# A change to a kernel

A Trainium2 kernel in raw Bass. Each change is traced through the code before it is run; then its result is given, and at the end why.

## The inputs

From the reference program:

~~~python
kernel_name = 'mk_decoder_preln_d1_seqx_r8_0a733c'
~~~

The reference program's inputs, by name, type and shape:

~~~text
x: float32 [32, 64, 512]
ctx_4096: float32 [32, 64, 512]
pos_BxS2: int32 [32, 64]
mask_BxSxS2_ik0: int32 [32, 64, 64]
L0_attn_w_q: float32 [512, 512]
L0_attn_w_k: float32 [512, 512]
L0_attn_w_v: float32 [512, 512]
L0_attn_w_o: float32 [512, 512]
L0_xattn_Wq: float32 [512, 4096]
L0_xattn_Wk: float32 [512, 1024]
L0_xattn_Wv: float32 [512, 1024]
L0_xattn_Wo: float32 [4096, 512]
L0_ffn_gate: float32 [8, 16]
L0_ffn_kernel: float32 [512, 512]
L0_ffn_bias: float32 [512]
L0_ffn_lora_A: float32 [16, 32, 512]
L0_ffn_lora_B: float32 [16, 512, 32]
L0_ffn_lora_A_shared: float32 [32, 512]
L0_ffn_lora_B_shared: float32 [512, 32]
~~~

## The kernel

This version passes the check below. Parts that the changes do not touch are left out, as marked.

~~~python
import numpy as np
import concourse.bass as bass
from concourse import mybir
F32 = mybir.dt.float32
F32R = mybir.dt.float32r
I32 = mybir.dt.int32
ALU = mybir.AluOpType
ACT = mybir.ActivationFunctionType
AX = mybir.AxisListType
P = 128
BATCH, SEQ, HIDDEN = 32, 64, 512
TOKENS = BATCH * SEQ
TILES = TOKENS // P
BLOCK = 512
NB = TOKENS // BLOCK
TPB = BLOCK // P
KC = HIDDEN // P
# ... lines 18 to 22 left out
H2, KVH, D2 = 32, 8, 128
# ... lines 24 to 31 left out
def need(engine, semaphore, value):
    if not isinstance(value, int) or value > 0:
        engine.wait_ge(semaphore, value)
# ... lines 35 to 38 left out
def product3(nc, out, chunks, before=lambda c: None):
# ... lines 40 to 60 left out
    def sb(self, name, shape, dt=F32):
        return self.stack.enter_context(self.nc.sbuf_tensor(self.prefix + name, shape, dt))
    def ps(self, name, shape=(P, 512)):
        return self.stack.enter_context(self.nc.psum_tensor(self.prefix + name, list(shape), F32))
    def sem(self, name):
        return self.stack.enter_context(self.nc.semaphore(self.prefix + name))
# ... lines 67 to 93 left out
def norm_and_values(nc, stack_type, norm1, xt_hi, xt_lo, v1, ident, wv_dram):
    with stack_type() as stack:
# ... lines 96 to 103 left out
        w_in, w_hi, w_ready = m.sem("w_in"), m.sem("w_hi"), m.sem("w_ready")
# ... lines 105 to 141 left out
        def _(dve):
# ... lines 143 to 147 left out
            def body(n, u):
# ... lines 149 to 152 left out
                nc.vector.tensor_tensor(t_lo[u][:, :, :], ps_t[u][:, :].rearrange("p (c n) -> p c n", c=KC),
                                        t_hi[u][:, :, :], ALU.subtract).then_inc(tile_lo, 1)
                if isinstance(n, int) and n == 0:
                    dve.wait_ge(w_hi, 1)
                    nc.vector.tensor_tensor(wv_lo[:, :, :], wv_raw[:, :, :], wv_hi[:, :, :], ALU.subtract).then_inc(w_ready, 1)
# ... lines 158 to 182 left out
def self_attention(nc, stack_type, x, norm2, xt_hi, xt_lo, v1, ident, wq_dram, wk_dram, wo_dram, heads_dram):
    with stack_type() as stack:
        m = Memory(nc, stack, "p3_")
        SCALE = 1.0 / float(np.sqrt(np.float32(D1)))
        ITS = G1 * NB
        UNITS, UB = 4, BLOCK // SEQ // 4
        UNITS_ALL = ITS * UNITS
        BB = BLOCK // SEQ
        raw = {w: m.sb(f"raw_{w}", [P, KC, P]) for w in "qk"}
        w_hi = {w: m.sb(f"w{w}_hi", [P, KC, P], F32R) for w in "qk"}
        w_lo = {w: m.sb(f"w{w}_lo", [P, KC, P], F32R) for w in "qk"}
# ... lines 194 to 211 left out
        raw_in = {w: m.sem(f"raw_in_{w}") for w in "qko"}
        part_hi = {w: m.sem(f"part_hi_{w}") for w in "qko"}
        ready = {w: m.sem(f"ready_{w}") for w in "qko"}
# ... lines 215 to 217 left out
        s_done, s_max, s_shifted = m.sem("s_done"), m.sem("s_max"), m.sem("s_shifted")
# ... lines 219 to 226 left out
        def _(sp):
            sp.dma_start(heads[:, :], heads_dram).then_inc(heads_in, 16)
            for g in range(G1):
                need(sp, ready["q"], g)
                sp.dma_start(raw["q"][:, :, :], wq_dram[:, :, g * P:(g + 1) * P]).then_inc(raw_in["q"], 16)
                need(sp, ready["k"], g)
                sp.dma_start(raw["k"][:, :, :], wk_dram[:, :, g * P:(g + 1) * P]).then_inc(raw_in["k"], 16)
                need(sp, ready["o"], g)
                sp.dma_start(wo_raw[:, :], wo_dram[g * P:(g + 1) * P, :]).then_inc(raw_in["o"], 16)
        def split_hi(act, w, g, after, count):
# ... lines 237 to 239 left out
            nc.scalar.activation(dst, src, ACT.Copy).then_inc(part_hi[w], 1)
        def split_lo(dve, w, g):
# ... lines 242 to 246 left out
            sub.then_inc(ready[w], 1)
        @block.tensor
        def _(pe):
# ... lines 250 to 255 left out
            def scores(n):
                it, u = n // UNITS, n % UNITS
                need(pe, q_spread, it + 1)
                need(pe, k_spread, it + 1)
                need(pe, s_shifted, n - 1)
                for r in range(UB):
                    b = u * UB + r
                    mm = nc.tensor.matmul(ps_s[n % 2][:, r * KSETS * SEQ:(r + 1) * KSETS * SEQ],
                                          q_x[it % 2][:, b, :, :].rearrange("p e q -> p (e q)"),
                                          k_x[it % 2][:, b, :, :].rearrange("p j k -> p (j k)"), start=True, stop=True)
                mm.then_inc(s_done, 1)
            def turn(n):
                need(pe, p_norm, n + 1)
                need(pe, pt_copied, n)
                for i in range(UB * KSETS // 2):
                    tr = nc.tensor.transpose(ps_p[:, i * P:(i + 1) * P], pn[n % 2][:, 2 * i:2 * i + 2, :].rearrange("p j k -> p (j k)"),
                                             ident[:, :])
                tr.then_inc(p_turned, 1)
            def mix(n):
                it, u = n // UNITS, n % UNITS
                need(pe, pt_copied, n + 1)
                if u == 0:
                    need(pe, v_ready, it + 1)
                    need(pe, out_lo, it)
                for r in range(UB):
                    b = u * UB + r
                    for c in range(HPG1 // 2):
                        half, e = c % (KSETS // 2), c // (KSETS // 2)
                        mm = nc.tensor.matmul(ps_o[c * 2 * D1:(c + 1) * 2 * D1, b * SEQ:(b + 1) * SEQ], v_x[it % 2][:, b, c, :],
                                              pt[n % 2][:, r * KSETS // 2 + half, e * SEQ:(e + 1) * SEQ], start=True, stop=True)
                mm.then_inc(pv_done, 1)
            def output(it, pair):
                need(pe, out_lo, it + 1)
                need(pe, ready["o"], group_of(it) + 1)
                need(pe, y_added, it * 2 + pair)
                for t in (2 * pair, 2 * pair + 1):
                    product3(nc, ps_y[:, t % 2, :], [(o_hi[:, t * P:(t + 1) * P], o_lo[:, t * P:(t + 1) * P],
                                                      wo_hi[:, :], wo_lo[:, :])]).then_inc(y_done, 1)
# ... lines 294 to 317 left out
        def _(act):
# ... lines 319 to 332 left out
            def exponentials(n):
                need(act, s_shifted, n + 1)
                need(act, p_norm, n - 1)
                nc.scalar.activation(p[n % 2][:, :, :], s[n % 2][:, :, :], ACT.Exp, scale=SCALE).then_inc(p_exp, 1)
            def copy_turned(n):
                need(act, p_turned, n + 1)
                need(act, pv_done, n - 1)
                nc.scalar.activation(pt[n % 2].rearrange("p i q -> p (i q)"), ps_p[:, :], ACT.Copy).then_inc(pt_copied, 1)
            def outputs_hi(it):
                need(act, pv_done, (it + 1) * UNITS)
                need(act, y_done, it * TPB)
                nc.scalar.activation(o_hi[:, :], ps_o[:, :], ACT.Copy).then_inc(out_hi, 1)
# ... lines 345 to 372 left out
        def _(dve):
            def shift(n):
                sc = ps_s[n % 2][:, :].rearrange("p (j k) -> p j k", k=SEQ)
                need(dve, s_done, n + 1)
                nc.vector.tensor_reduce(mx[n % 2][:, :], sc, AX.X, ALU.max).then_inc(s_max, 1)
                need(dve, s_max, n + 1)
                need(dve, p_exp, n - 1)
                nc.vector.tensor_tensor(s[n % 2][:, :, :], sc, mx[n % 2][:, :].unsqueeze(2).broadcast_to([P, UB * KSETS, SEQ]),
                                        ALU.subtract).then_inc(s_shifted, 1)
            def invert(n):
                need(dve, p_exp, n + 1)
                nc.vector.tensor_reduce(total[n % 2][:, :], p[n % 2][:, :, :], AX.X, ALU.add).then_inc(p_sum, 1)
                need(dve, p_sum, n + 1)
                need(dve, p_norm, n - 1)
                nc.vector.reciprocal(inv[n % 2][:, :], total[n % 2][:, :]).then_inc(p_inv, 1)
            def outputs_lo(it):
                need(dve, out_hi, it + 1)
                nc.vector.tensor_tensor(o_lo[:, :], ps_o[:, :], o_hi[:, :], ALU.subtract).then_inc(out_lo, 1)
# ... lines 391 to 399 left out
            def add(it, pair):
                first = block_of(it) * TPB + 2 * pair
                need(dve, y_done, it * TPB + 2 * pair + 2)
                need(dve, y_added, it * 2 + pair)
                xs = x[:, first:first + 2, :]
                nc.vector.tensor_tensor(xs, ps_y[:, :, :], xs, ALU.add).then_inc(y_added, 1)
                if group_of(it) == G1 - 1:
                    need(dve, y_added, it * 2 + pair + 1)
                    for t in range(2):
                        norm2.collect(nc, first + t)
# ... lines 410 to 441 left out
        def _(pool):
            def normalise_p(n):
                need(pool, p_inv, n + 1)
                need(pool, p_turned, n - 1)
                nc.gpsimd.tensor_tensor(pn[n % 2][:, :, :], p[n % 2][:, :, :], inv[n % 2][:, :].unsqueeze(2).broadcast_to([P, UB * KSETS, SEQ]),
                                        ALU.mult).then_inc(p_norm, 1)
# ... lines 448 to 455 left out
def keys_and_values(nc, stack_type, x, norm1, ident, x_dram, ident_dram, pos_dram, table_dram, ctx_dram, wk_dram, wv_dram,
                    k_scr, v_scr, cos_scr, sin_scr):
    with stack_type() as stack:
        m = Memory(nc, stack, "p1_")
        NKV = KVH * D2
# ... lines 461 to 464 left out
        raw = {w: m.sb(f"raw_{w}", [P, KC, NKV]) for w in "kv"}
        w_hi = {w: m.sb(f"w{w}_hi", [P, KC, NKV], F32R) for w in "kv"}
        w_lo = {w: m.sb(f"w{w}_lo", [P, KC, NKV], F32R) for w in "kv"}
        c_raw = [raw["k"][:, :, 0:BLOCK]] + [raw["v"][:, :, 0:BLOCK]] * (NB - 1)
        c_hi, c_lo = ([m.sb(f"c_{part}{i}", [P, KC, BLOCK], F32R) for i in range(2)] for part in ("hi", "lo"))
        ra, rb = m.sb("ra", [P, BLOCK]), m.sb("rb", [P, BLOCK])
# ... lines 471 to 482 left out
        part_hi, ready = {w: m.sem(f"part_hi_{w}") for w in "kv"}, {w: m.sem(f"ready_{w}") for w in "kv"}
# ... lines 484 to 492 left out
        def _(sp):
            for c in range(KC):
                sp.dma_start(c_raw[0][:, c, :], ctx_dram[:, c, 0:BLOCK]).then_inc(c_in0[c], 16)
                sp.dma_start(raw["v"][:, c, 0:BLOCK], wv_dram[:, c, 0:BLOCK]).then_inc(v_raw_in[c], 16)
            sp.dma_start(ident[:, :], ident_dram).then_inc(id_in, 16)
            for c in range(KC):
                sp.dma_start(raw["v"][:, c, BLOCK:NKV], wv_dram[:, c, BLOCK:NKV]).then_inc(v_raw_in[KC + c], 16)
            sp.wait_ge(c_ready, KC)
            for i in range(KVH):
                sp.dma_start(raw["k"][:, :, i * D2:(i + 1) * D2], wk_dram[:, :, i * D2:(i + 1) * D2]).then_inc(k_raw_in[i // 2], 16)
            def load_tokens(t):
                sp.dma_start(x[:, t, :], x_dram[:, t, :]).then_inc(x_in[t // KVH], 16)
            def store_tables(i):
                out, table = ((cos_scr, cos_t), (sin_scr, sin_t))[i % 2]
                cols = slice(i // 2 * BLOCK, (i // 2 + 1) * BLOCK)
                sp.dma_start(out[:, cols], table[:, cols]).then_inc(tables_out, 16)
# ... lines 509 to 511 left out
            def store_values(b, i):
                need(sp, v_copied, b * KVH + i + 1)
                t, g0 = i % TPB, (i // TPB) * (KVH // NH)
                sp.dma_start(v_scr[g0:g0 + KVH // NH, ds(b, 1), :, t, :].rearrange("g b p d -> p (g b) d"),
                             v_out[i % 2][:, :].rearrange("p (g d) -> p g d", d=D2)).then_inc(v_stored[i % 2], 16)
            def first():
# ... lines 518 to 524 left out
            def load_context(b):
                need(sp, c_ready, b * KC)
                sp.wait_ge(ready["v"], NH * KC)
                sp.dma_start(c_raw[b], ctx_dram[:, :, ds(b * BLOCK, BLOCK)]).then_inc(c_in, 16)
# ... lines 529 to 538 left out
            blocks(first, body)
# ... lines 540 to 544 left out
        def _(pool):
# ... lines 546 to 549 left out
            def body(b):
                for i in range(KVH):
# ... lines 552 to 554 left out
                    nc.gpsimd.tensor_tensor(k_out[i % 2][:, :], ra[:, :], rb[:, :], ALU.add).then_inc(k_added, 1)
            blocks(lambda: body(0), body)
        @block.scalar
        def _(act):
            def context_hi(b, c):
                nc.scalar.activation(c_hi[b % 2][:, c, :], c_raw[b][:, c, :], ACT.Copy).then_inc(c_part, 1)
            def value_weights_hi(n):
                h, c = n // KC, n % KC
                act.wait_ge(v_raw_in[n], 16)
                cols = slice(h * BLOCK, (h + 1) * BLOCK)
                nc.scalar.activation(w_hi["v"][:, c, cols], raw["v"][:, c, cols], ACT.Copy).then_inc(part_hi["v"], 1)
            def key_weights_hi(i):
                act.wait_ge(k_raw_in[i // 2], 32)
                cols = slice(i * D2, (i + 1) * D2)
                nc.scalar.activation(w_hi["k"][:, :, cols], raw["k"][:, :, cols], ACT.Copy).then_inc(part_hi["k"], 1)
            def copy_values(b, i):
                need(act, v_done, b * KVH + i + 1)
                need(act, v_stored[i % 2], (b * (KVH // 2) + i // 2) * 16)
                nc.scalar.activation(v_out[i % 2][:, :], ps_v[i % 2][:, :], ACT.Copy).then_inc(v_copied, 1)
            def first():
# ... lines 575 to 583 left out
                for n in range(2 * NB):
                    act.wait_ge(row_turned, n + 1)
                    dst = (cos_t, sin_t)[n % 2]
                    nc.scalar.activation(dst[:, (n // 2) * BLOCK:(n // 2 + 1) * BLOCK], ps_r[n % 2][:, :], ACT.Copy).then_inc(row_copied, 1)
# ... lines 588 to 599 left out
            blocks(first, body)
        @block.vector
        def _(dve):
            def context_lo(b, c):
                need(dve, c_part, b * KC + c + 1)
                nc.vector.tensor_tensor(c_lo[b % 2][:, c, :], c_raw[b][:, c, :], c_hi[b % 2][:, c, :], ALU.subtract).then_inc(c_ready, 1)
            def value_weights_lo(n):
                h, c = n // KC, n % KC
                dve.wait_ge(part_hi["v"], n + 1)
                cols = slice(h * BLOCK, (h + 1) * BLOCK)
                nc.vector.tensor_tensor(w_lo["v"][:, c, cols], raw["v"][:, c, cols], w_hi["v"][:, c, cols], ALU.subtract).then_inc(ready["v"], 1)
            def key_weights_lo(i):
                dve.wait_ge(part_hi["k"], i + 1)
                cols = slice(i * D2, (i + 1) * D2)
                nc.vector.tensor_tensor(w_lo["k"][:, :, cols], raw["k"][:, :, cols], w_hi["k"][:, :, cols], ALU.subtract).then_inc(ready["k"], 1)
            def rotate(b, i):
                n = b * KVH + i
                need(dve, k_done, n + 1)
                need(dve, k_added, n)
                rotate_terms(nc, ps_k[i % 2], cos_t[:, ds(b * BLOCK, BLOCK)], sin_t[:, ds(b * BLOCK, BLOCK)], ra, rb).then_inc(k_terms, 1)
            def first():
# ... lines 621 to 628 left out
                for i in range(KVH):
                    rotate(0, i)
                    if i < KC:
                        context_lo(1, i)
            def body(b):
                for i in range(KVH):
                    rotate(b, i)
# ... lines 636 to 642 left out
            blocks(first, body)
        @block.tensor
        def _(pe):
            def keys(b, i, before=lambda c: None):
                need(pe, k_terms, b * KVH + i - 1)
                cols = slice(i * D2, (i + 1) * D2)
                product3(nc, ps_k[i % 2][:, :], [(w_hi["k"][:, c, cols], w_lo["k"][:, c, cols], c_hi[b % 2][:, c, :], c_lo[b % 2][:, c, :])
                                                 for c in range(KC)], before).then_inc(k_done, 1)
            def values(b, i, before=lambda c: None):
                need(pe, v_copied, b * KVH + i - 1)
                t, h = i % TPB, i // TPB
                tile, cols = slice(t * P, (t + 1) * P), slice(h * BLOCK, (h + 1) * BLOCK)
                product3(nc, ps_v[i % 2][:, :], [(c_hi[b % 2][:, c, tile], c_lo[b % 2][:, c, tile], w_hi["v"][:, c, cols], w_lo["v"][:, c, cols])
                                                 for c in range(KC)], before).then_inc(v_done, 1)
            def weights_and_context(c):
                pe.wait_ge(c_ready, c + 1)
                pe.wait_ge(ready["v"], c + 1)
            def first():
                values(0, 0, weights_and_context)
                for i in range(1, KVH):
                    if i == TPB:
                        pe.wait_ge(ready["v"], NH * KC)
# ... lines 665 to 667 left out
                for n in range(2 * NB):
                    blk, part = n // 2, n % 2
                    need(pe, row_copied, n - 1)
                    for t in range(TPB):
                        tr = nc.tensor.transpose(ps_r[part][:, t * P:(t + 1) * P], rows[:, blk * TPB + t, part * D2:(part + 1) * D2], ident[:, :])
                    tr.then_inc(row_turned, 1)
                for i in range(KVH):
                    pe.wait_ge(ready["k"], i + 1)
# ... lines 676 to 680 left out
            blocks(first, body)
def cross_attention(nc, stack_type, x, norm2, norm3, xt_hi, xt_lo, cos_t, sin_t, bound, ident, mask_dram, cos_scr, sin_scr,
                    wq_dram, wo_dram, k_scr, v_scr):
    with stack_type() as stack:
        m = Memory(nc, stack, "p4_")
        SCALE = 1.0 / float(np.sqrt(np.float32(D2)))
        ITS, H = KVH * NB, HPG2
        PAIR, UT = 2, TPB // 2
# ... lines 689 to 701 stand in the diff
        xn = [pn[i].rearrange("p j k -> p (j k)") for i in range(2)]
        pt_hi, pt_lo = (m.sb(n, [P, UT, H * SEQ], F32R) for n in ("pt_hi", "pt_lo"))
        mx, total, inv = (m.sb(n, [P, SETS]) for n in ("mx", "total", "inv"))
        o_hi, o_lo = (m.sb(n, [P, UT, H, 2, SEQ], F32R) for n in ("o_hi", "o_lo"))
        ps_s, ps_p = m.ps("ps_s"), m.ps("ps_p")
        ps_q, ps_o, ps_y = ([m.ps(f"{n}{i}") for i in range(2)] for n in ("ps_q", "ps_o", "ps_y"))
# ... lines 708 to 715 stand in the diff
        p_exp, p_sum, p_inv, p_norm, p_turned = (m.sem(n) for n in ("p_exp", "p_sum", "p_inv", "p_norm", "p_turned"))
        pt_part, pt_ready = m.sem("pt_part"), m.sem("pt_ready")
        pv_done, out_hi, out_lo, y_done, y_added = (m.sem(n) for n in ("pv_done", "out_hi", "out_lo", "y_done", "y_added"))
        block = stack.enter_context(nc.Block())
        def tokens(it):
            return slice(it % NB * BLOCK, (it % NB + 1) * BLOCK)
        def output_of(n):
            return n // 2 // NB, n // 2 % NB * TPB + n % 2 * UT
# ... lines 724 to 735 stand in the diff
            sp.dma_start(sin_t[:, :], sin_scr).then_inc(tables_in, 16)
            load_q(0, 2)
# ... lines 738 to 770 stand in the diff
            def scores(n):
                if n >= HALVES:
                    return
                it, half = n // 2, n % 2
                need(pe, q_added, (it + 1) * H)
                need(pe, k_in, (it + 1) * 16)
                need(pe, s_bound, n)
                for j in range(UB):
                    cols = slice((half * UB + j) * SEQ, (half * UB + j + 1) * SEQ)
# ... lines 780 to 786 stand in the diff
                need(pe, pt_ready, n)
                for t in range(UT):
                    for pair in range(PAIR):
                        i = t * PAIR + pair
                        tr = nc.tensor.transpose(ps_p[:, i * P:(i + 1) * P],
                                                 pn[n % 2][:, pair * UB + 2 * t:pair * UB + 2 * t + 2, :].rearrange("p b k -> p (b k)"), ident[:, :])
                tr.then_inc(p_turned, 1)
            def mix(n):
                it, half = n // 2, n % 2
                need(pe, v_ready, it + 1)
                need(pe, pt_ready, n + 1)
                need(pe, out_lo, n)
                for t in range(UT):
                    tile = slice((half * UT + t) * P, (half * UT + t + 1) * P)
                    for i, (v, pt) in enumerate(((v_hi, pt_hi), (v_hi, pt_lo), (v_lo, pt_hi))):
                        for r in range(2):
                            rows = slice(r * SEQ, (r + 1) * SEQ)
                            mm = nc.tensor.matmul(ps_o[r][:, t * H * SEQ:(t + 1) * H * SEQ], v[rows, tile], pt[rows, t, :],
                                                  start=(i == 0), stop=(i == 2))
                mm.then_inc(pv_done, 1)
            def output(n, t):
# ... lines 808 to 816 stand in the diff
                    mm = nc.tensor.matmul(ps_y[t][:, :], ol, w_hi["o"][h][:, :], start=False, stop=(h == H - 1))
                mm.then_inc(y_done, 1)
            def turn_tile(t):
                need(pe, xn_ready, t + 1)
                need(pe, all_lo, t - 1)
                transpose_chunks(nc, ps_t[t % 2], xn[t % 2], ident).then_inc(transposed, 1)
            for t in range(TPB):
                turn_tile(t)
            need(pe, all_lo, TPB)
# ... lines 826 to 848 stand in the diff
        def _(act):
            def load_kv(it):
                if it >= ITS:
                    return
                g, b = it // NB, it % NB
                need(act, s_done, (it - 1) * 2)
                act.dma_start(k_t[it % 2][:, :], k_scr[g, b, :, :]).then_inc(k_in, 16)
                need(act, v_loaded, it * 16)
                need(act, v_ready, it)
                act.dma_start(v_in[:, :], v_scr[g, b, :, :, :].rearrange("p t d -> p (t d)")).then_inc(v_loaded, 16)
            def values_hi(it):
                need(act, v_loaded, (it + 1) * 16)
                need(act, pv_done, it * 2)
                nc.scalar.activation(v_hi[:, :], v_in[:, :], ACT.Copy).then_inc(v_part, 1)
            def exponentials(n):
                if n >= HALVES:
                    return
                need(act, s_shifted, n + 1)
                need(act, p_norm, n)
                nc.scalar.activation(p[:, :, :], s[:, :, :], ACT.Exp, scale=SCALE).then_inc(p_exp, 1)
            def turned_hi(n):
                need(act, p_turned, n + 1)
                need(act, pv_done, n)
                nc.scalar.activation(pt_hi.rearrange("p t q -> p (t q)"), ps_p[:, :], ACT.Copy).then_inc(pt_part, 1)
            def outputs_hi(n):
                if n < 0:
                    return
                need(act, pv_done, n + 1)
                need(act, y_done, n * UT)
                for r in range(2):
                    nc.scalar.activation(o_hi[:, :, :, r, :], ps_o[r][:, :].rearrange("p (t h q) -> p t h q", t=UT, h=H), ACT.Copy).then_inc(out_hi, 1)
            load_kv(0)
            norm2.finish_scalar(nc, act)
            for b, weights in enumerate(((0, 1), (), (2, 3), ())):
                for h in weights:
                    split_q_hi(act, 0, h)
                for t in range(b * TPB, (b + 1) * TPB):
# ... lines 886 to 913 stand in the diff
            def shift(n):
                if n >= HALVES:
                    return
                first = n // 2 % NB * (BLOCK // SEQ) + n % 2 * UB
                limits = bound[:, first:first + UB, :].rearrange("p b k -> p (b k)").unsqueeze(1).broadcast_to([P, PAIR, UB * SEQ])
                need(dve, s_done, n + 1)
# ... lines 920 to 925 left out
                nc.vector.tensor_tensor(s[:, :, :], s[:, :, :], mx[:, :].unsqueeze(2).broadcast_to([P, SETS, SEQ]),
                                        ALU.subtract).then_inc(s_shifted, 1)
            def invert(n):
                need(dve, p_exp, n + 1)
                nc.vector.tensor_reduce(total[:, :], p[:, :, :], AX.X, ALU.add).then_inc(p_sum, 1)
                need(dve, p_sum, n + 1)
                need(dve, p_norm, n)
                nc.vector.reciprocal(inv[:, :], total[:, :]).then_inc(p_inv, 1)
            def rotate(it, h):
                if it >= ITS:
                    return
                k = it * H + h
                need(dve, q_done, k + 1)
                need(dve, q_added, k)
                rotate_terms(nc, ps_q[h % 2], cos_t[:, tokens(it)], sin_t[:, tokens(it)], ra, rb).then_inc(q_terms, 1)
            def turned_lo(n):
                need(dve, pt_part, n + 1)
                nc.vector.tensor_tensor(pt_lo.rearrange("p t q -> p (t q)"), ps_p[:, :], pt_hi.rearrange("p t q -> p (t q)"),
                                        ALU.subtract).then_inc(pt_ready, 1)
            def outputs_lo(n):
                if n < 0:
                    return
                for r in range(2):
                    need(dve, out_hi, 2 * n + r + 1)
                    d = nc.vector.tensor_tensor(o_lo[:, :, :, r, :], ps_o[r][:, :].rearrange("p (t h q) -> p t h q", t=UT, h=H),
                                                o_hi[:, :, :, r, :], ALU.subtract)
                d.then_inc(out_lo, 1)
            def add(n, t):
                if n < 0:
                    return
                g, tile = output_of(n)
                need(dve, y_done, n * UT + t + 1)
                nc.vector.tensor_tensor(x[:, tile + t, :], ps_y[t][:, :], x[:, tile + t, :], ALU.add).then_inc(y_added, 1)
                if g == KVH - 1:
                    need(dve, y_added, n * UT + t + 1)
                    norm3.collect(nc, tile + t)
# ... lines 962 to 966 left out
            for b in range(NB):
                for t in range(b * TPB, (b + 1) * TPB):
# ... lines 969 to 971 left out
                    nc.vector.tensor_tensor(xt_lo[:, :, t * P:(t + 1) * P], ps_t[t % 2][:, :].rearrange("p (c n) -> p c n", c=KC),
                                            xt_hi[:, :, t * P:(t + 1) * P], ALU.subtract).then_inc(all_lo, 1)
                if b == 0:
                    dve.wait_ge(tables_in, 32)
                else:
                    rotate(0, b - 1)
                if b == 2:
                    dve.wait_ge(mask_in, 32)
                    nc.vector.tensor_scalar(bound[:, :, :], bound[:, :, :].bitcast(I32), 0, OPEN, ALU.not_equal, ALU.mult).then_inc(masked, 1)
# ... lines 981 to 1011 stand in the diff
        @block.gpsimd
        def _(pool):
            def normalise_p(n):
                need(pool, p_inv, n + 1)
                need(pool, p_turned, n - 1)
                nc.gpsimd.tensor_tensor(pn[n % 2][:, :, :], p[:, :, :], inv[:, :].unsqueeze(2).broadcast_to([P, SETS, SEQ]),
                                        ALU.mult).then_inc(p_norm, 1)
            def add_terms(it, h):
# ... lines 1020 to 1027 stand in the diff
            for w, h in (("q", 0), ("q", 1), ("q", 2), ("q", 3), ("add", 0), ("add", 1), ("add", 2), ("add", 3)):
                if w == "add":
# ... lines 1030 to 1051 stand in the diff
        GT = TILES // LB
        GTOK = GT * P
        gate, eye = m.sb("gate", [P, NCH, LB]), m.sb("eye", [P, RANK])
        pick = m.sb("pick", [P, NCH, LB, RANK])
        la, lb = m.sb("la", [P, NCH, HIDDEN]), m.sb("lb", [P, NCH, HIDDEN])
        a_all = m.sb("a_all", [P, KC, LB * RANK])
        as_raw = m.sb("as_raw", [P, KC, RANK])
        bs_raw = m.sb("bs_raw", [2 * RANK, HIDDEN])
        a_hi, a_lo = m.sb("a_hi", [P, KC, P], F32R), m.sb("a_lo", [P, KC, P], F32R)
        b_raw = m.sb("b_raw", [RANK, LB, HIDDEN])
        b_hi = [m.sb(f"b_hi{q}", [P, HIDDEN], F32R) for q in range(2)]
        b_lo = [m.sb(f"b_lo{q}", [P, HIDDEN], F32R) for q in range(2)]
        w_raw = m.sb("w_raw", [P, KC, HIDDEN])
        w_hi, w_lo = m.sb("w_hi", [P, KC, HIDDEN], F32R), m.sb("w_lo", [P, KC, HIDDEN], F32R)
        bias = m.sb("bias", [P, HIDDEN])
        xn = [m.sb(f"xn{u}", [P, HIDDEN]) for u in range(2)]
# ... lines 1068 to 1070 left out
        y = [m.sb(f"y{u}", [P, HIDDEN]) for u in range(2)]
        yb = [m.sb(f"yb{u}", [P, HIDDEN]) for u in range(2)]
# ... lines 1073 to 1095 left out
        def _(sp):
# ... lines 1097 to 1104 left out
            sp.dma_start(bias[:, :], bias_dram.broadcast_to([P, HIDDEN])).then_inc(loads["w"], 16)
# ... lines 1106 to 1114 left out
        def _(pool):
# ... lines 1116 to 1118 left out
            def body(n, q):
                for u in range(GT):
# ... lines 1121 to 1123 left out
                    nc.gpsimd.tensor_tensor(yb[u][:, :], y[u][:, :], bias[:, :], ALU.add).then_inc(y_biased, 1)
            groups(pool, body)
        @block.scalar
        def _(act):
            norm3.finish_scalar(nc, act)
            for c in range(KC):
                act.wait_ge(a_done, c + 1)
                nc.scalar.activation(a_all[:, c, :], ps_a[c % 2][:, 0:LB * RANK], ACT.Copy).then_inc(a_copied, 1)
            act.wait_ge(loads["w"], 32)
            nc.scalar.activation(w_hi[:, :, :], w_raw[:, :, :], ACT.Copy).then_inc(w_part, 1)
            act.wait_ge(zeroed, 6)
            act.wait_ge(loads["shared"], 32)
            nc.scalar.activation(a_hi[:, :, RANK:2 * RANK], as_raw[:, :, :], ACT.Copy).then_inc(shared_hi, 1)
            for q in range(2):
                nc.scalar.activation(b_hi[q][RANK:2 * RANK, :], bs_raw[RANK:2 * RANK, :], ACT.Copy).then_inc(shared_hi, 1)
            act.wait_ge(bm_done, 1)
            for b in range(NPC):
                nc.scalar.activation(b_raw[:, b, :], ps_y[0][b * RANK:(b + 1) * RANK, :], ACT.Copy).then_inc(b_copied, 1)
            def rank_parts(n):
                need(act, r_done, n + 1)
                need(act, y_done, n * GT)
                nc.scalar.activation(r_hi[:, :], ps_r[:, 0:GTOK], ACT.Copy).then_inc(rank_hi, 1)
            def body(n, q):
                for u in range(GT):
# ... lines 1148 to 1150 left out
                    nc.scalar.activation(t_hi[q][:, :, u * P:(u + 1) * P], ps_t[u][:, :].rearrange("p (c n) -> p c n", c=KC), ACT.Copy).then_inc(tile_hi, 1)
                need(act, r_done, n)
                nc.scalar.activation(a_hi[:, :, 0:RANK], a_all[:, :, ds(n * RANK, RANK)], ACT.Copy).then_inc(ag_hi, 1)
                need(act, y_done, (n - 1) * GT)
                nc.scalar.activation(b_hi[q][0:RANK, :].unsqueeze(1), b_raw[:, ds(n, 1), :], ACT.Copy).then_inc(bg_hi, 1)
# ... lines 1156 to 1162 left out
        def _(dve):
# ... lines 1164 to 1176 left out
            nc.vector.tensor_tensor(w_lo[:, :, :], w_raw[:, :, :], w_hi[:, :, :], ALU.subtract).then_inc(w_ready, 1)
            dve.wait_ge(zeroed, 6)
            dve.wait_ge(shared_hi, 3)
            nc.vector.tensor_tensor(a_lo[:, :, RANK:2 * RANK], as_raw[:, :, :], a_hi[:, :, RANK:2 * RANK], ALU.subtract).then_inc(shared_ready, 1)
            for q in range(2):
                nc.vector.tensor_tensor(b_lo[q][RANK:2 * RANK, :], bs_raw[RANK:2 * RANK, :], b_hi[q][RANK:2 * RANK, :],
                                        ALU.subtract).then_inc(shared_ready, 1)
# ... lines 1184 to 1186 left out
            def rank_parts(n):
                need(dve, rank_hi, n + 1)
                nc.vector.tensor_tensor(r_lo[:, :], ps_r[:, 0:GTOK], r_hi[:, :], ALU.subtract).then_inc(rank_lo, 1)
            def add(n):
                for u in range(GT):
                    t = n * GT + u
                    need(dve, y_done, t + 1)
                    need(dve, y_biased, t - 1)
                    nc.vector.tensor_tensor(y[u][:, :].unsqueeze(1), ps_y[u][:, :].unsqueeze(1), x[:, ds(t, 1), :], ALU.add).then_inc(y_added, 1)
            def body(n, q):
# ... lines 1197 to 1199 left out
                for u in range(GT):
                    t = n * GT + u
                    need(dve, tile_hi, t + 1)
                    nc.vector.tensor_tensor(t_lo[q][:, :, u * P:(u + 1) * P], ps_t[u][:, :].rearrange("p (c n) -> p c n", c=KC),
                                            t_hi[q][:, :, u * P:(u + 1) * P], ALU.subtract).then_inc(tile_lo, 1)
                need(dve, ag_hi, n + 1)
                nc.vector.tensor_tensor(a_lo[:, :, 0:RANK], a_all[:, :, ds(n * RANK, RANK)], a_hi[:, :, 0:RANK], ALU.subtract).then_inc(ag_ready, 1)
                need(dve, bg_hi, n + 1)
                nc.vector.tensor_tensor(b_lo[q][0:RANK, :].unsqueeze(1), b_raw[:, ds(n, 1), :], b_hi[q][0:RANK, :].unsqueeze(1),
                                        ALU.subtract).then_inc(bg_ready, 1)
                if exists(n - 1, LB):
                    rank_parts(n - 1)
                    add(n - 1)
            groups(dve, body)
            rank_parts(LB - 1)
            add(LB - 1)
        @block.tensor
        def _(pe):
# ... lines 1218 to 1243 left out
            def linear(n, q):
                for u in range(GT):
                    t, tile = n * GT + u, slice(u * P, (u + 1) * P)
                    need(pe, y_added, t - 1)
                    for c in range(KC):
                        nc.tensor.matmul(ps_y[u][:, :], t_hi[q][:, c, tile], w_hi[:, c, :], start=(c == 0), stop=False)
# ... lines 1250 to 1343 left out
~~~

## The check

Each version is built for the chip and then run in the instruction-level simulator with its race detector on. The run must end, and the outputs must be finite and agree with the reference within bounds. A version can fail by a data race, a semaphore race, a deadlock, NaN or inf, wrong values, a read of memory that it has not written, or a refusal by the build. The simulator fills memory that was never written with NaN and refuses most reads of bytes that still belong to an earlier tile.

## Change 1, to the kernel above

~~~diff
--- before.py
+++ after.py
@@ -689,13 +689,14 @@
         UB = UT * P // SEQ
         SETS = PAIR * UB
         HALVES = 2 * ITS
-        raw = {"q": [m.sb(f"raw_q{i}", [P, HIDDEN]) for i in range(2)], "o": [m.sb(f"raw_o{i}", [P, HIDDEN]) for i in range(H)]}
+        RING = H + 2
+        raw = [m.sb(f"raw{h}", [P, HIDDEN]) for h in range(H)]
         w_hi = {w: [m.sb(f"w{w}_hi{h}", [P, HIDDEN], F32R) for h in range(H)] for w in "qo"}
         w_lo = {w: [m.sb(f"w{w}_lo{h}", [P, HIDDEN], F32R) for h in range(H)] for w in "qo"}
         k_t = [m.sb(f"k_t{i}", [P, BLOCK]) for i in range(2)]
         v_in = m.sb("v_in", [P, BLOCK])
         v_hi, v_lo = m.sb("v_hi", [P, BLOCK], F32R), m.sb("v_lo", [P, BLOCK], F32R)
-        q_rot = m.sb("q_rot", [P, H, BLOCK])
+        q_rot = m.sb("q_rot", [P, RING, BLOCK])
         ra, rb = m.sb("ra", [P, BLOCK]), m.sb("rb", [P, BLOCK])
         s, p = m.sb("s", [P, SETS, SEQ]), m.sb("p", [P, SETS, SEQ])
         pn = [m.sb(f"pn{i}", [P, SETS, SEQ]) for i in range(2)]
@@ -708,8 +709,9 @@
         ps_t = ps_o
         mask_in, masked, tables_in = m.sem("mask_in"), m.sem("masked"), m.sem("tables_in")
         xn_ready, transposed, all_hi, all_lo = (m.sem(n) for n in ("xn_ready", "transposed", "all_hi", "all_lo"))
-        raw_in = {"q": [m.sem(f"raw_in_q{i}") for i in range(2)], "o": [m.sem(f"raw_in_o{i}") for i in range(H)]}
-        part_hi, ready = {w: m.sem(f"part_hi_{w}") for w in "qo"}, {w: m.sem(f"ready_{w}") for w in "qo"}
+        raw_in = [m.sem(f"raw_in{h}") for h in range(H)]
+        part_hi = {w: m.sem(f"part_hi_{w}") for w in "qo"}
+        q_ready, o_ready = m.sem("q_ready"), [m.sem(f"o_ready{h}") for h in range(H)]
         k_in, v_loaded, v_part, v_ready = (m.sem(n) for n in ("k_in", "v_loaded", "v_part", "v_ready"))
         q_done, q_terms, q_added = m.sem("q_done"), m.sem("q_terms"), m.sem("q_added")
         s_done, s_bound, s_max, s_shifted = m.sem("s_done"), m.sem("s_bound"), m.sem("s_max"), m.sem("s_shifted")
@@ -724,12 +726,12 @@
         @block.sync
         def _(sp):
             def load_q(g, h):
-                need(sp, ready["q"], 4 * g + h - 1)
-                sp.dma_start(raw["q"][h % 2][:, :].rearrange("p (c d) -> p c d", c=KC),
-                             wq_dram[:, :, (g * H + h) * D2:(g * H + h + 1) * D2]).then_inc(raw_in["q"][h % 2], 16)
+                need(sp, o_ready[h], g)
+                sp.dma_start(raw[h][:, :].rearrange("p (c d) -> p c d", c=KC),
+                             wq_dram[:, :, (g * H + h) * D2:(g * H + h + 1) * D2]).then_inc(raw_in[h], 16)
             def load_o(g, h):
-                need(sp, ready["o"], 4 * (g - 1) + h + 1)
-                sp.dma_start(raw["o"][h][:, :], wo_dram[(g * H + h) * D2:(g * H + h + 1) * D2, :]).then_inc(raw_in["o"][h], 16)
+                need(sp, q_ready, 4 * g + h + 1)
+                sp.dma_start(raw[h][:, :], wo_dram[(g * H + h) * D2:(g * H + h + 1) * D2, :]).then_inc(raw_in[h], 16)
             load_q(0, 0)
             load_q(0, 1)
             sp.dma_start(cos_t[:, :], cos_scr).then_inc(tables_in, 16)
@@ -738,33 +740,39 @@
             load_q(0, 3)
             for r in range(2):
                 sp.dma_start(bound[r * SEQ:(r + 1) * SEQ, :, :].bitcast(I32), mask_dram).then_inc(mask_in, 16)
-            for h in range(H):
-                load_o(0, h)
-            for g in range(1, KVH):
+            for g in range(KVH):
                 for h in range(H):
                     load_o(g, h)
-                for h in range(H):
-                    load_q(g, h)
+                if g + 1 < KVH:
+                    for h in range(H):
+                        load_q(g + 1, h)
         def split_q_hi(act, g, h):
-            need(act, raw_in["q"][h % 2], (2 * g + h // 2 + 1) * 16)
+            need(act, raw_in[h], (2 * g + 1) * 16)
             need(act, q_done, (g * NB - 1) * H + h + 1)
-            nc.scalar.activation(w_hi["q"][h][:, :], raw["q"][h % 2][:, :], ACT.Copy).then_inc(part_hi["q"], 1)
+            nc.scalar.activation(w_hi["q"][h][:, :], raw[h][:, :], ACT.Copy).then_inc(part_hi["q"], 1)
         def split_q_lo(pool, g, h):
             need(pool, part_hi["q"], 4 * g + h + 1)
-            nc.gpsimd.tensor_tensor(w_lo["q"][h][:, :], raw["q"][h % 2][:, :], w_hi["q"][h][:, :], ALU.subtract).then_inc(ready["q"], 1)
+            nc.gpsimd.tensor_tensor(w_lo["q"][h][:, :], raw[h][:, :], w_hi["q"][h][:, :], ALU.subtract).then_inc(q_ready, 1)
         def split_o_hi(act, g, h):
-            need(act, raw_in["o"][h], (g + 1) * 16)
+            need(act, raw_in[h], (2 * g + 2) * 16)
             need(act, y_done, g * NB * TPB)
-            nc.scalar.activation(w_hi["o"][h][:, :], raw["o"][h][:, :], ACT.Copy).then_inc(part_hi["o"], 1)
-        def split_o_lo(dve, g, h):
+            nc.scalar.activation(w_hi["o"][h][:, :], raw[h][:, :], ACT.Copy).then_inc(part_hi["o"], 1)
+        def split_o_lo_vector(dve, g, h):
             need(dve, part_hi["o"], 4 * g + h + 1)
-            nc.vector.tensor_tensor(w_lo["o"][h][:, :], raw["o"][h][:, :], w_hi["o"][h][:, :], ALU.subtract).then_inc(ready["o"], 1)
+            nc.vector.tensor_tensor(w_lo["o"][h][:, :], raw[h][:, :], w_hi["o"][h][:, :], ALU.subtract).then_inc(o_ready[h], 1)
+        def split_o_lo_pool(pool, g, h):
+            need(pool, part_hi["o"], 4 * g + h + 1)
+            nc.gpsimd.tensor_tensor(w_lo["o"][h][:, :], raw[h][:, :], w_hi["o"][h][:, :], ALU.subtract).then_inc(o_ready[h], 1)
+        def place(it, h):
+            return (it * H + h) % RING
+        def heads_ahead(n):
+            return [(n // 2 + 1, 2), (n // 2 + 1, 3)] if n % 2 == 0 else [(n // 2 + 2, 0), (n // 2 + 2, 1)]
         @block.tensor
         def _(pe):
             def queries(it, h, before=lambda c: None):
                 if it >= ITS:
                     return
-                need(pe, ready["q"], 4 * (it // NB) + h + 1)
+                need(pe, q_ready, 4 * (it // NB) + h + 1)
                 need(pe, q_terms, it * H + h - 1)
                 product3(nc, ps_q[h % 2][:, :], [(w_hi["q"][h][:, c * P:(c + 1) * P], w_lo["q"][h][:, c * P:(c + 1) * P],
                                                   xt_hi[:, c, tokens(it)], xt_lo[:, c, tokens(it)]) for c in range(KC)], before).then_inc(q_done, 1)
@@ -780,7 +788,7 @@
                     for h in range(H):
                         rows = slice(h % PAIR * SEQ, (h % PAIR + 1) * SEQ)
                         mm = nc.tensor.matmul(ps_s[rows, (h // PAIR * UB + j) * SEQ:(h // PAIR * UB + j + 1) * SEQ],
-                                              q_rot[:, h, cols], k_t[it % 2][:, cols], start=True, stop=True)
+                                              q_rot[:, place(it, h), cols], k_t[it % 2][:, cols], start=True, stop=True)
                 mm.then_inc(s_done, 1)
             def turn(n):
                 need(pe, p_norm, n + 1)
@@ -808,9 +816,9 @@
                 if n < 0:
                     return
                 need(pe, out_lo, n + 1)
-                need(pe, ready["o"], 4 * (n // 2 // NB) + H)
                 need(pe, y_added, n * UT + t - 1)
                 for h in range(H):
+                    need(pe, o_ready[h], n // 2 // NB + 1)
                     oh, ol = (o[:, t, h, :, :].rearrange("p r q -> p (r q)") for o in (o_hi, o_lo))
                     nc.tensor.matmul(ps_y[t][:, :], oh, w_hi["o"][h][:, :], start=(h == 0), stop=False)
                     nc.tensor.matmul(ps_y[t][:, :], oh, w_lo["o"][h][:, :], start=False, stop=False)
@@ -826,23 +834,19 @@
             for h in range(H):
                 queries(0, h, lambda c: turn_tile((h + 1) * TPB + c) if h + 1 < NB else None)
             need(pe, all_lo, TILES)
+            queries(1, 0)
+            queries(1, 1)
             scores(0)
-            for it in range(ITS):
-                n = 2 * it
-                queries(it + 1, 0)
+            for n in range(HALVES):
+                if n > 0:
+                    mix(n - 1)
+                turn(n)
                 scores(n + 1)
+                for it, h in heads_ahead(n):
+                    queries(it, h)
                 output(n - 1, 0)
-                queries(it + 1, 1)
-                turn(n)
                 output(n - 1, 1)
-                queries(it + 1, 2)
-                mix(n)
-                queries(it + 1, 3)
-                output(n, 0)
-                turn(n + 1)
-                output(n, 1)
-                scores(n + 2)
-                mix(n + 1)
+            mix(HALVES - 1)
             output(HALVES - 1, 0)
             output(HALVES - 1, 1)
         @block.scalar
@@ -886,28 +890,27 @@
                     need(act, transposed, t + 1)
                     nc.scalar.activation(xt_hi[:, :, t * P:(t + 1) * P], ps_t[t % 2][:, :].rearrange("p (c n) -> p c n", c=KC),
                                          ACT.Copy).then_inc(all_hi, 1)
+            exponentials(0)
             for h in range(H):
                 split_o_hi(act, 0, h)
-            for it in range(ITS):
-                n, g, b = 2 * it, it // NB, it % NB
+            for n in range(HALVES):
+                it, g, step = n // 2, n // (2 * NB), n % (2 * NB)
                 outputs_hi(n - 1)
-                exponentials(n)
-                values_hi(it)
-                if b == NB - 1 and g + 1 < KVH:
-                    split_q_hi(act, g + 1, 3)
-                load_kv(it + 1)
-                exponentials(n + 1)
                 turned_hi(n)
-                if b == 0 and g > 0:
+                if n % 2 == 0:
+                    values_hi(it)
+                if step == 1 and g > 0:
                     for h in range(H):
                         split_o_hi(act, g, h)
-                outputs_hi(n)
-                if b == NB - 2 and g + 1 < KVH:
+                if step == 4 and g + 1 < KVH:
                     split_q_hi(act, g + 1, 0)
                     split_q_hi(act, g + 1, 1)
-                turned_hi(n + 1)
-                if b == NB - 2 and g + 1 < KVH:
+                if step == 5 and g + 1 < KVH:
                     split_q_hi(act, g + 1, 2)
+                    split_q_hi(act, g + 1, 3)
+                exponentials(n + 1)
+                if n % 2 == 0:
+                    load_kv(it + 1)
             outputs_hi(HALVES - 1)
         @block.vector
         def _(dve):
@@ -981,31 +984,29 @@
                     dve.wait_ge(masked, 1)
                     nc.vector.tensor_scalar(bound[:, :, :], bound[:, :, :], MASKED, None, ALU.add).then_inc(masked, 1)
             rotate(0, H - 1)
-            for h in range(H):
-                split_o_lo(dve, 0, h)
             dve.wait_ge(masked, 2)
+            rotate(1, 0)
+            rotate(1, 1)
             shift(0)
-            for it in range(ITS):
-                n, g, b = 2 * it, it // NB, it % NB
+            for h in range(2):
+                split_o_lo_vector(dve, 0, h)
+            invert(0)
+            for n in range(HALVES):
+                g, step = n // (2 * NB), n % (2 * NB)
+                add(n - 2, 1)
                 outputs_lo(n - 1)
-                invert(n)
-                rotate(it + 1, 0)
+                turned_lo(n)
                 shift(n + 1)
+                if step == 1 and g > 0:
+                    for h in range(2):
+                        split_o_lo_vector(dve, g, h)
+                first, second = heads_ahead(n)
+                rotate(*first)
+                if n + 1 < HALVES:
+                    invert(n + 1)
+                rotate(*second)
                 add(n - 1, 0)
-                invert(n + 1)
-                rotate(it + 1, 1)
-                turned_lo(n)
-                add(n - 1, 1)
-                if b == 0 and g > 0:
-                    for h in range(H):
-                        split_o_lo(dve, g, h)
-                rotate(it + 1, 2)
-                outputs_lo(n)
-                rotate(it + 1, 3)
-                add(n, 0)
-                turned_lo(n + 1)
-                add(n, 1)
-                shift(n + 2)
+            add(HALVES - 2, 1)
             outputs_lo(HALVES - 1)
             for t in range(UT):
                 add(HALVES - 1, t)
@@ -1020,8 +1021,8 @@
                 if it >= ITS:
                     return
                 need(pool, q_terms, it * H + h + 1)
-                need(pool, s_done, it * 2)
-                nc.gpsimd.tensor_tensor(q_rot[:, h, :], ra[:, :], rb[:, :], ALU.add).then_inc(q_added, 1)
+                need(pool, s_done, 2 * ((it * H + h - RING) // H + 1))
+                nc.gpsimd.tensor_tensor(q_rot[:, place(it, h), :], ra[:, :], rb[:, :], ALU.add).then_inc(q_added, 1)
             def values_lo(it):
                 need(pool, v_part, it + 1)
                 nc.gpsimd.tensor_tensor(v_lo[:, :], v_in[:, :], v_hi[:, :], ALU.subtract).then_inc(v_ready, 1)
@@ -1030,22 +1031,29 @@
                     add_terms(0, h)
                 else:
                     split_q_lo(pool, 0, h)
-            for it in range(ITS):
-                n, g, b = 2 * it, it // NB, it % NB
-                normalise_p(n)
-                add_terms(it + 1, 0)
-                values_lo(it)
-                if b == NB - 1 and g + 1 < KVH:
+            add_terms(1, 0)
+            add_terms(1, 1)
+            for h in range(2, H):
+                split_o_lo_pool(pool, 0, h)
+            normalise_p(0)
+            for n in range(HALVES):
+                it, g, step = n // 2, n // (2 * NB), n % (2 * NB)
+                if n % 2 == 0:
+                    values_lo(it)
+                if step == 1 and g > 0:
+                    for h in range(2, H):
+                        split_o_lo_pool(pool, g, h)
+                if step == 4 and g + 1 < KVH:
+                    split_q_lo(pool, g + 1, 0)
+                    split_q_lo(pool, g + 1, 1)
+                if step == 5 and g + 1 < KVH:
+                    split_q_lo(pool, g + 1, 2)
                     split_q_lo(pool, g + 1, 3)
-                normalise_p(n + 1)
-                add_terms(it + 1, 1)
-                add_terms(it + 1, 2)
-                if b == NB - 2 and g + 1 < KVH:
-                    split_q_lo(pool, g + 1, 0)
-                add_terms(it + 1, 3)
-                if b == NB - 2 and g + 1 < KVH:
-                    split_q_lo(pool, g + 1, 1)
-                    split_q_lo(pool, g + 1, 2)
+                first, second = heads_ahead(n)
+                add_terms(*first)
+                if n + 1 < HALVES:
+                    normalise_p(n + 1)
+                add_terms(*second)
 def lora_linear(nc, stack_type, x, norm3, ident, gate_dram, eye_dram, la_dram, lb_dram, as_dram, bs_dram, w_dram, bias_dram, out_dram):
     with stack_type() as stack:
         m = Memory(nc, stack, "p5_")
~~~

### Trace

1. Hunks in order.
 - Buffers: `raw` becomes four [128,512] tiles shared by q and o (before, 2+4). `q_rot` grows from 4 to RING=6 slots.
 - Semaphores: `raw_in[h]`, `q_ready`, `o_ready[h]` replace the old sets.
 - SP: q and o loads alternate on one tile per head.
 - Splits: o low parts for heads 0,1 go on Vector and for 2,3 on Pool. `place` and `heads_ahead` are new.
 - PE: `scores` indexes by `place`, `output` waits per head, and the loop now runs over n = 0..63.
 - ACT, DVE and Pool: loops are re-ordered per half, and the `s_done` wait in `add_terms` is changed.

2. Space and constants. H=4, NB=4, ITS=32, HALVES=64, UB=4, SETS=8. `raw` loses 2 tiles of 2 KiB per partition and `q_rot` gains 2 slots of 2 KiB, so growth is zero. Semaphores go from 6+2 to 4+1+4, one more; the Trainium skill's overview gives 256 per core.

3. Does a shared `raw[h]` get overwritten early?
 - `load_o(g,h)` waits `q_ready` at 4g+h+1. `q_ready` is raised only by Pool's `split_q_lo`, in order of h. That split waits `part_hi["q"]`, so both readers of the q weights are done.
 - `load_q(g+1,h)` waits `o_ready[h]` at g+1, raised by the low split, which waits `part_hi["o"]`.
 - Loads on one head are therefore strictly alternating: q of group g is load 2g+1, o is load 2g+2. The waits `(2 * g + 1) * 16` and `(2 * g + 2) * 16` match, and no two DMAs on one `raw_in[h]` are in flight at once. The skill's DMA page warns of exactly that sharing; the chain excludes it.
 - Each `o_ready[h]` has one raising engine: 0,1 Vector; 2,3 Pool.

4. Are weights overwritten while matmuls read them?
 - `split_o_hi(g,h)` waits `y_done` 16g. Each n gives two increments and a group has 8 values of n, so 16g covers output(8g-1,1). The low split follows through `part_hi`.
 - For q, g=1, h=0 waits `q_done` (4-1)*4+0+1=13, which is queries(3,0), the last old reader. Heads 1 to 3 wait 14, 15, 16.

5. Is the six-slot ring safe? For k=4it+h the former occupant is k-6, of iteration (k-6)//4, and both its halves are read at `s_done` 2*((k-6)//4+1).
 - k=4,5: (−2)//4=−1, giving 0, no wait; slots 4 and 5 are fresh.
 - k=6,7: waits 2, so scores(0) and scores(1) have read slots 0 and 1.
 - k=10: 4//4=1, waits 4, scores(3).
 - k=127: 121//4=30, waits 62, scores(61), the last of iteration 30.

 Readers wait `q_added` (it+1)*4 before using the slots, all raised by Pool. No stale slot is read.

6. Does the prologue deadlock?
 - PE: queries(0,*), then queries(1,0) needing `q_terms` 3 and queries(1,1) needing 4, then scores(0) needing `q_added` 4 and `k_in` 16.
 - DVE: rotate(0,3), rotate(1,0) with `q_done` 5 and `q_added` 4, rotate(1,1), then shift(0).
 - Pool: add_terms(1,0), add_terms(1,1), then o splits for heads 2 and 3, needing `part_hi["o"]` 3 and 4.
 - ACT: exponentials(0) needs shift(0), then the four high splits.
 - DVE splits heads 0,1 after shift(0), then invert(0); Pool then normalises.

 Nothing waits backward. `load_q(0,2)` no longer needs any release, and its tile is fresh.

7. One steady trip, n=2 (it=1).
 - PE mix(1): `pt_ready` 2 from DVE trip 1, `v_ready` 1, `out_lo` 1 from DVE trip 1.
 - turn(2): `p_norm` 3 from Pool trip 1, `pt_ready` 2.
 - scores(3): `s_bound` 3 from shift(2) in DVE trip 1.
 - queries(2,2), k=10: `q_terms` 9 from rotate(2,0) in trip 1. queries(2,3): 10 from rotate(2,1).
 - output(1,0): `out_lo` 2 from DVE trip 2, `y_added` 1 from add(0,0) in trip 1. output(1,1): `y_added` 2 from add(0,1), the first act of DVE trip 2.
 - ACT: outputs_hi(1) needs `pv_done` 2 and `y_done` 2; turned_hi(2); values_hi(1) needs `pv_done` 2; exponentials(3) needs `s_shifted` 4 and `p_norm` 3.
 - DVE: rotate(2,2) needs `q_added` 10 from Pool trip 1. invert(3) needs exponentials(3). rotate(2,3) needs `q_added` 11; add_terms(2,2) needs `s_done` 4, raised by scores(3) above.
 - Pool: add_terms(2,2), normalise_p(3), add_terms(2,3), in an order matching DVE's rotate, invert, rotate.
 - add(1,0) needs `y_done` 3, from output(1,0).

 The trip closes with each wait met by an earlier trip or an earlier place in this one.

8. Group edges. At n=4 ACT splits q heads 0,1 of group 1 (`q_done` 13, 14 from PE trip 3), Pool follows, and PE trip 5 runs queries(4,0) with `q_ready` 5. At n=5 heads 2,3 (`q_done` 15, 16 from trip 4) feed PE trip 6. At n=9 ACT waits `y_done` 16, given by output(7,1) in PE trip 8; output(8,*) in trip 9 then waits `o_ready[h]` 2. DVE's and Pool's splits at n=9 precede invert(10) and normalise_p(10), while ACT splits before exponentials(10). SP reached load_o(1,h) after `q_ready` 5 to 8 at n=4,5. No cycle.

9. Does moving load_kv disturb `k_t`, `v_in` or their semaphores? load_kv(it+1) waits `s_done` 2it, covering scores(2it-1), the last reader of that `k_t`. It follows exponentials(2it+1), which implies scores(2it+1) ran and the earlier key load landed, so `k_in` increments cannot mix. `v_loaded` and `v_ready` it+1 cover `v_in`. scores(2it+2) is in PE trip 2it+1, after it.

10. Single buffers and PSUM. `p`: exponentials(n) waits `p_norm` n, which implies `p_sum` and `p_inv`. `ps_p`: turn waits `pt_ready`; DVE reads after ACT through `pt_part`. `ps_o`: mix(n) waits `out_lo` n, and DVE waits `out_hi` per bank. `ps_y[t]`: `y_added` 2n+t-1 covers add(n-1,t). `o_hi`: `y_done` 2n. `pn` aliases `xn`, but normalise_p(0) follows scores(0), queued behind all transposes on PE, whose matmuls complete in order. The guard on `s` sits in omitted lines of `shift`, left unaltered; DVE's invert(n) waits `p_exp` n+1 before shift(n+1) anyway.

11. Last trips. n=60 takes heads (31,2),(31,3); n=61 to 63 ask for it ≥ 32 and return at once on PE, DVE and Pool. add order is (61,1),(62,0) in trip 63, then (62,1), outputs_lo(63), (63,0),(63,1). output(63,1) needs `y_added` 126, met by add(62,1). outputs_hi(63) needs `y_done` 126, met in trip 63. All end.

12. Legality. The new Pool subtract uses SBUF only, with fp32 inputs and an F32R output, the form `split_q_lo` already has; the PSUM prohibition for GpSimd is respected. No printed line keeps an old name such as `ready["q"]` or `split_o_lo(`.

13. Weighing. No fault was found. The riskiest access is the ring write `q_rot[:, place(it, h), :]`, closed by `need(pool, s_done, 2 * ((it * H + h - RING) // H + 1))`. The forecast is a pass, with residual doubt for omitted lines.

Verdict before the run: it passes the check (chance of passing: 91 in 100).

### Result

The version passed the check. It also gave the right result on a Trainium2 chip.

## Why change 1 passed

A near version deadlocked:

~~~text
DeadlockException: Deadlock detected!
simulate(): machine quiescent with 7 timeline(s) still parked — deadlock:
  Core 0: ACT waits for PL, PL waits for ACT.
  The program has branches, so an instruction said to be still to come may never run.
  Core 0: ACT is stuck at I-12888 (DMACopy, kernel.py:862): p4_v_ready (Sem205) is 0 and must be >= 1. PL I-16167 (TensorTensor, kernel.py:1029) would add 1, but PL is stuck at it; 31 more instructions would add to it.
[cut]
~~~

From that version to this one:

~~~diff
--- before.py
+++ after.py
@@ -894,5 +894,4 @@
             for h in range(H):
                 split_o_hi(act, 0, h)
-            load_kv(1)
             for n in range(HALVES):
                 it, g, step = n // 2, n // (2 * NB), n % (2 * NB)
@@ -910,7 +909,7 @@
                     split_q_hi(act, g + 1, 2)
                     split_q_hi(act, g + 1, 3)
-                if n % 2 == 1:
-                    load_kv(it + 2)
                 exponentials(n + 1)
+                if n % 2 == 0:
+                    load_kv(it + 1)
             outputs_hi(HALVES - 1)
         @block.vector
~~~

The easiest place to break is the ACT order around `load_kv`. It waits `need(act, v_ready, it)` before its value DMA into the single `v_in`. `v_ready` rises only in Pool's `values_lo`, which waits `v_part`, raised only by ACT's own `values_hi`. So the rule, from the code, is that `load_kv(k)` must stand after `values_hi(k-1)` on ACT.

This version places `load_kv(it + 1)` under `if n % 2 == 0:` at the end of trip n=2·it, after `values_hi(it)`, so Pool can supply `v_ready` it+1. Its `s_done` wait of 2·it is also already met.

The near version called `load_kv(1)` before the loop. The message shows ACT stuck at I-12888, a DMACopy, with `p4_v_ready` 0 and needing 1. That is the value DMA, since the key DMA waits only on `s_done`. PL I-16167, the TensorTensor that would add 1, is itself stuck: it is `values_lo(0)`, waiting `v_part` 1 from `values_hi(0)`, which ACT would issue only in trip 0.

The other moved call fails alike (not run separately): `load_kv(it + 2)` at n=1 needs `v_ready` 2, while `values_hi(1)` stands in trip n=2.

The trace in hindsight. The forecast was right. Steps 5 to 8 decided it by closing the ring, prologue, steady trip and group edges; their numbers recount. Step 9 covers overwriting of `k_t` and `v_in`, but does not show that `values_hi(it)` precedes `load_kv(it+1)` on ACT, the order the near version broke. Step 7's trip also omits `load_kv(2)`, so its closing claim on each wait was not fully shown.

Step 12 is false in "with fp32 inputs": `w_hi["o"]` is F32R, so one input is fp32 and one F32R, as in `split_q_lo`. Its sentence on old names holds only inside `cross_attention`: `self_attention` still prints `ready["q"]`, for a dictionary of its own. Step 10 mentions an omitted guard in `shift` but does not need it. The pass settles the doubt over omitted lines for the simulator, and the chip run gave the right result.

To carry over. When a load is moved on an in-order queue, trace each semaphore it waits on back through the other engine; if that chain starts at an instruction on the same queue, that instruction must stand before the load.
